# A change to a kernel

A Trainium2 kernel in raw Bass. Each change is traced through the code before it is run; then its result is given, and at the end why.

## The inputs

From the reference program:

~~~python
kernel_name = 'mk_gps_d2_gnn_r8_21a7ee'
~~~

The reference program's inputs, by name, type and shape:

~~~text
x: float32 [1250, 512]
src: int32 [20000]
dst: int32 [20000]
edge_attr_8: float32 [20000, 8]
L0_gnn_ln_g: float32 [512]
L0_gnn_ln_b: float32 [512]
L0_gnn_Wq: float32 [512, 512]
L0_gnn_bq: float32 [512]
L0_gnn_Wk: float32 [512, 512]
L0_gnn_bk: float32 [512]
L0_gnn_Wv: float32 [512, 512]
L0_gnn_bv: float32 [512]
L0_gnn_W1: float32 [512, 512]
L0_gnn_b1: float32 [512]
L0_gnn_W2: float32 [512, 512]
L0_gnn_b2: float32 [512]
L0_mix_Wqkv: float32 [1536, 512]
L0_mix_Wout: float32 [512, 512]
L0_mix_bout: float32 [512]
L0_ffn_Wg: float32 [512, 8]
L0_ffn_bg: float32 [8]
L0_ffn_W1: float32 [8, 512, 256]
L0_ffn_b1: float32 [8, 256]
L0_ffn_W2: float32 [8, 256, 512]
L0_ffn_b2: float32 [8, 512]
L1_gnn_W1l: float32 [512, 512]
L1_gnn_b1l: float32 [512]
L1_gnn_W1r: float32 [512, 512]
L1_gnn_W2l: float32 [512, 512]
L1_gnn_b2l: float32 [512]
L1_gnn_W2r: float32 [512, 512]
L1_gnn_ln1_w: float32 [512]
L1_gnn_ln1_b: float32 [512]
L1_gnn_ln2_w: float32 [512]
L1_gnn_ln2_b: float32 [512]
L1_mix_Wq: float32 [512, 512]
L1_mix_Wk: float32 [512, 512]
L1_mix_Wv: float32 [512, 512]
L1_mix_Wo: float32 [512, 512]
L1_mix_bo: float32 [512]
L1_mix_proj: float32 [266, 64]
L1_ffn_Wg: float32 [512, 16]
L1_ffn_bg: float32 [16]
L1_ffn_We: float32 [16, 512, 512]
L1_ffn_be: float32 [16, 512]
~~~

## The kernel

This version passes the check below. Parts that the changes do not touch are left out, as marked.

~~~python
from collections import namedtuple
from contextlib import ExitStack
import concourse.bass as bass
from concourse import mybir
import numpy as np
P = 128
N = 1250
D = 512
E = 20000
H = 8
HD = D // H
NT = 10
NP = NT * P
LAST = N - (NT - 1) * P
KC = D // P
# ... lines 16 to 19 left out
ST = 176
# ... lines 21 to 63 left out
class Build:
# ... lines 65 to 67 left out
    def over(self, name, new, shape, dt=F32, words=0):
        return self.nc.alloc_sbuf_tensor_at(f"s{self.stage}_{new}", shape, dt, offset=self.where[name] + 4 * words)
    def tools(self, ctx, sems):
        nc = self.nc
        self.stage = n = self.stage + 1
        def sb(name, shape, dt=F32):
            self.where[name] = -(-nc.sbuf_base // 32) * 32
            return ctx.enter_context(nc.sbuf_tensor(f"s{n}_{name}", shape, dt))
        ps = lambda name, shape, dt=F32: ctx.enter_context(nc.psum_tensor(f"s{n}_{name}", shape, dt))
        self.held = held = []
        ctx.callback(self.clear, held)
        s = namedtuple("Semaphores", sems)(*[self.semaphore(f"{n}_{self.stage}") for n in sems.split()])
        return sb, ps, s
# ... lines 81 to 84 left out
    def semaphore(self, name):
# ... lines 86 to 97 left out
    def take(self):
        n, k = self.n, len(self.banks)
        self.n += 1
        if n >= k:
            self.pe.wait_ge(self.free, n - k + 1)
        return self.banks[n % k]
    def done(self, ins):
        ins.then_inc(self.full, 1)
class Emptier:
    def __init__(self, eng, banks, full, free):
        self.eng, self.banks, self.full, self.free, self.n = eng, banks, full, free, 0
    def take(self):
        self.n += 1
        self.eng.wait_ge(self.full, self.n)
        return self.banks[(self.n - 1) % len(self.banks)]
    def done(self, ins):
        ins.then_inc(self.free, 1)
    def all_done(self):
        self.eng.wait_ge(self.free, self.n)
def product(nc, dst, lhs, rhs, first=True, last=True):
    for i, (x, y) in enumerate(zip(lhs, rhs)):
        ins = nc.tensor.matmul(dst, x, y, start=first and i == 0, stop=last and i == len(lhs) - 1)
    return ins
def product3(nc, dst, lh, ll, rh, rl):
    return product(nc, dst, lh + ll + lh, rh + rh + rl)
def tile(x, t):
    return [x[:, c, t * P:(t + 1) * P] for c in range(x.shape[1])]
def chunks(w, c0=0, cw=D):
    return [w[:, c, c0:c0 + cw] for c in range(w.shape[1])]
def transposes(nc, fill, rows, ident, t0, nt, c):
    dst = fill.take()
# ... lines 129 to 131 left out
class Norm:
# ... lines 133 to 135 left out
    def stats(self, link, rows, stats_sem):
# ... lines 137 to 156 left out
class RowNorm:
# ... lines 158 to 160 left out
    def stats(self, dve, link, rows, n):
# ... lines 162 to 181 left out
def prepare(b, top):
# ... lines 183 to 185 left out
    b.iota_h = psb("iota_h", [P, NP], F16)
# ... lines 187 to 191 left out
    b.R0 = psb("R0", [P, NT, D])
    b.xnT = psb("xnT", [P, KC, NP])
# ... lines 194 to 208 left out
    with ExitStack() as ctx:
        sb, ps, s = b.tools(ctx, "cst_in iota_in x_in ids_in ew_in gb_in zeroed stats roots root2 scaled xn tp tp_free onehot "
                                "chain_v counted offs_ps based pairs mm mm_free ids rec_ready pad_ready zero_in "
                                "pad_out kv_sb consts lnb")
        w_in = [b.semaphore(f"w_in{i}") for i in range(2)]
# ... lines 214 to 217 left out
        xn = xn_reg[:, :].rearrange("p (t d) -> p t d", t=NT)
# ... lines 219 to 233 left out
        before = sb("before", [EP, EP], BF16)
# ... lines 235 to 240 left out
        bank = [ps(f"bank{i}", [P, D]) for i in range(8)]
# ... lines 242 to 300 left out
            def take():
                n[0] += 1
                act.wait_ge(s.tp, n[0])
                return bank[(n[0] - 1) % 4]
# ... lines 305 to 444 left out
            def take():
                n[0] += 1
                if n[0] > 4:
                    pe.wait_ge(s.tp_free, n[0] - 4)
                return bank[(n[0] - 1) % 4]
# ... lines 450 to 508 left out
def linear_attention(b, top):
    nc, a, cst = b.nc, b.a, b.cst
    ident = cst[:, 0:128]
    with ExitStack() as ctx:
        sb, ps, s = b.tools(ctx, "fa fa_free fd fd_free kmax kexp qsub qexp qn v_in krow qT_in ctx_in cv ca "
                                "dst_oh dst_ps dst_sb deg_out deg_in degmax")
        w_in = [b.semaphore(f"mw_in{i}") for i in range(3)]
# ... lines 516 to 539 left out
        bank = [ps(f"bank{i}", [P, D]) for i in range(8)]
# ... lines 541 to 561 left out
        def _(pe):
# ... lines 563 to 569 left out
            def fill_d():
# ... lines 571 to 574 left out
                if n >= 4:
                    pe.wait_ge(s.fd_free, n - 3)
# ... lines 577 to 581 left out
            pe.wait_ge(w_in[1], 16)
            for m in range(KC):
                for c0, cw in CH:
# ... lines 585 to 588 left out
                    last.then_inc(s.fa, 1)
# ... lines 590 to 594 left out
            pe.wait_ge(w_in[0], 16)
            pe.wait_ge(w_in[2], 16)
# ... lines 597 to 599 left out
            for m in range(KC):
                pe.wait_ge(s.kexp, m + 1)
                for t0, nt in GRP:
# ... lines 603 to 605 left out
                    last.then_inc(s.fa, 1)
            for t0, nt in GRP:
                pe.wait_ge(s.qn, t0 + nt)
                for m in range(KC):
# ... lines 610 to 612 left out
                    last.then_inc(s.fa, 1)
            pe.wait_ge(s.v_in, NT)
            pe.wait_ge(s.krow, 3 * KC)
            for m in range(KC):
# ... lines 617 to 620 left out
                last.then_inc(s.fd, 1)
            pe.wait_ge(s.qT_in, 3 * KC)
            for m in range(KC):
                pe.wait_ge(s.ctx_in, m + 1)
                for c0, cw in CH:
                    dst = fill_a()
                    nc.tensor.matmul(dst[:, 0:cw], cx[:, m, :], qT[:, m, c0:c0 + cw], start=True, stop=True).then_inc(s.fa, 1)
# ... lines 628 to 630 left out
        def _(act):
            n = [0]
            def empty(out, shape, sem):
                act.wait_ge(s.fa, n[0] + 1)
# ... lines 635 to 638 left out
                nc.scalar.activation(out, src, ACT.Copy).then_inc(s.fa_free, 1)
# ... lines 640 to 651 left out
            act.wait_ge(s.fa_free, n[0])
# ... lines 653 to 656 left out
            act.wait_ge(s.fa_free, n[0])
# ... lines 658 to 661 left out
            act.wait_ge(s.fa_free, n[0])
# ... lines 663 to 666 left out
            act.wait_ge(s.fa_free, n[0])
        @block.vector
        def _(dve):
# ... lines 670 to 682 left out
            nc.vector.tensor_tensor(oh_lo[:EP, :, :], hilo[:, 1, :].unsqueeze(2).broadcast_to([EP, ET, LB]),
                                    cst[:EP, 128:128 + LB].unsqueeze(1).broadcast_to([EP, ET, LB]),
                                    ALU.is_equal).then_inc(s.dst_oh, 1)
            for m in range(KC):
                dve.wait_ge(s.fa_free, 3 * (m + 1))
# ... lines 688 to 698 left out
            for t in range(NT):
                dve.wait_ge(s.fd, t + 1)
                link(nc.vector.tensor_reduce(hm[:, t, 0, :], heads(bank[4 + t % 4][:, :]), AX.X, ALU.max))
                nc.vector.tensor_tensor(heads(q[:, t, :]), heads(bank[4 + t % 4][:, :]), each(hm[:, t, 0, :]),
                                        ALU.subtract).then_inc(s.qsub, 1)
                dve.wait_ge(s.qsub, t + 1)
                dve.sem_inc(s.fd_free, 1)
# ... lines 706 to 710 left out
            for m in range(KC):
                dve.wait_ge(s.fd, NT + m + 1)
# ... lines 713 to 730 left out
def edge_scores(b, top):
    nc, a = b.nc, b.a
    psb, _, _ = b.tools(top, "")
    b.AT = psb("AT", [P, NT, NP], F32R)
    b.AT_dram = nc.dram_tensor("AT_dram", (P, NT, NP), F32).ap()
    b.vals = psb("vals", [P, NT, D])
    b.den = psb("den", [P, NT, 3 * H])
# ... lines 738 to 743 left out
    b.recs = psb("recs", [P, ST, RW])
# ... lines 745 to 748 left out
    with ExitStack() as ctx:
        sb, ps, s = b.tools(ctx, "loaded q_in qh ql identb zeroed ids idsT dist away ohT qe prod red wv_in vs vs_free v_sb")
# ... lines 751 to 759 left out
        kbuf = [sb(f"kbuf{i}", [P, D]) if i % 2 else b.over("AT", f"kbuf{i}", [P, D], F32, AT_V + 3 * D + i // 2 * D) for i in range(KB)]
# ... lines 761 to 769 left out
        recs, W, cst = b.recs, b.W, b.cst
# ... lines 771 to 774 left out
        def _(sp):
            sp.dma_start(recs[:, :, :], b.rec_dram.rearrange("(p t) w -> p t w", p=P)).then_inc(s.loaded, 16)
# ... lines 777 to 799 left out
        def _(act):
            def high(j):
                act.wait_ge(s.q_in, 16 * (j + 1))
                nc.scalar.activation(qh[:, j, :], q_rows[:, j, :], ACT.Copy).then_inc(s.qh, 1)
# ... lines 804 to 812 left out
            for k, n in ((0, P), (1, TILES - P)):
                act.wait_ge(s.ids, k + 1)
                nc.scalar.activation(idsT[k][0:n, :], psD[k][0:n, 0:P], ACT.Copy).then_inc(s.idsT, 1)
# ... lines 816 to 821 left out
        def _(dve):
# ... lines 823 to 826 left out
            def low(j):
                dve.wait_ge(s.qh, j + 1)
                nc.vector.tensor_tensor(ql[:, j, :], q_rows[:, j, :], qh[:, j, :], ALU.subtract).then_inc(s.ql, 1)
# ... lines 830 to 865 left out
        def _(pe):
# ... lines 867 to 870 left out
            for k, n in ((0, P), (1, TILES - P)):
                nc.tensor.transpose(psD[k][0:n, 0:P], recs[:, k * P:k * P + n, 0], cst[:, 0:128]).then_inc(s.ids, 1)
# ... lines 873 to 904 left out
def edge_softmax(b, top):
    nc, cst = b.nc, b.cst
    G = ST // 16
    with ExitStack() as ctx:
        sb, ps, s = b.tools(ctx, "c srep_s tpw tps evac ends sel selc carried squared minus back spread tb fin less fw fw_free row1")
# ... lines 910 to 914 left out
        T = sb("T", [P, G, P])
# ... lines 916 to 925 left out
        bank = [ps(f"sb{i}", [P, D]) for i in range(8)]
        W, recs = b.W, b.recs
# ... lines 928 to 937 left out
        def _(dve):
            link = chain(dve, s.c)
            v = nc.vector
            v.tensor_copy(srep[:, :, :, :], recs[:, 0:ST, 3].rearrange("p (t g) -> p g t", t=16).unsqueeze(2).broadcast_to([P, G, H, 16])).then_inc(s.srep_s, 1)
# ... lines 942 to 985 left out
            def subtract(n):
                g0, g1 = third(n)
                dve.wait_ge(s.fin, n + 1)
                v.tensor_tensor(by_group(g0, g1), Wg[:, g0:g1, :, :].rearrange("p g h t -> p t (g h)"),
                                bank[3 + n][:, 0:(g1 - g0) * P].rearrange("p (x t) -> p t x", t=16), ALU.subtract).then_inc(s.less, 1)
# ... lines 991 to 1000 left out
        def _(pe):
# ... lines 1002 to 1014 left out
            def fold(m):
                dst = fw.take()
                lhs = chunks(b.w1T, m * P, P) if m < KC else [b1[:, c, :] for c in range(KC)]
                fw.done(product(nc, dst[:, :], lhs, chunks(b.w2)))
# ... lines 1019 to 1036 left out
        def _(act):
            for which, dst in ((0, flat(Ft)), (1, Wt)):
                for n in range(3):
                    w = (min(4 * n + 4, G) - 4 * n) * P
                    act.wait_ge(s.tps, 3 * which + n + 1)
                    nc.scalar.activation(dst[:, 4 * n * P:4 * n * P + w], bank[3 * which + n][:, 0:w], ACT.Copy).then_inc(s.evac, 1)
            fw = Emptier(act, bank[6:8], s.fw, s.fw_free)
            def folded(out):
                src = fw.take()
                fw.done(nc.scalar.activation(out, src[:, :], ACT.Copy))
            act.wait_ge(s.evac, 3)
            act.wait_ge(s.selc, 1)
            nc.scalar.activation(Y[:, 2:4, :].rearrange("h q (t g) -> h q t g", t=16),
                                 bank[1][:H, 0:16 * 2 * G].rearrange("h (t q g) -> h q t g", t=16, q=2), ACT.Copy).then_inc(s.carried, 1)
            for q, e in ((0, 0), (1, P - 1)):
# ... lines 1052 to 1055 left out
                nc.scalar.activation(M[q][:, :, :], M[q][:, :, :], ACT.Copy, scale=-BIG).then_inc(s.minus, 1)
# ... lines 1057 to 1062 left out
            folded(b.w12[:, 3, :])
            folded(b.b12[:, :])
            act.wait_ge(s.tpw, 3)
def edge_sums(b, top):
    nc = b.nc
    with ExitStack() as ctx:
        sb, ps, s = b.tools(ctx, "zeroed made0 made1 oh0 oh1 used ready kept counts rounded stored split cv")
        VB = 8
        arrived = [b.semaphore(f"v_in{i}") for i in range(VB)]
        made, oh_s = (s.made0, s.made1), (s.oh0, s.oh1)
        ohf = [sb(f"ohf{i}", [P, P]) for i in range(2)]
        ohb = [sb(f"ohb{i}", [P, P], BF16) for i in range(2)]
        ohd = [sb(f"ohd{i}", [P, NP], BF16) for i in range(2)]
        vw = [sb(f"vw{i}", [P, D]) for i in range(2)]
        vbuf = [sb(f"vbuf{i}", [P, D]) for i in range(VB)]
        W3 = sb("W3", [P, ST, 3 * H], BF16)
        rest = sb("rest", [P, ST, H])
        zeros = sb("zeros", [P, D])
        A32 = [sb(f"A32_{i}", [P, NP]) for i in range(2)]
        acc = ps("acc", [P, 2, 4, D])
        WIDE = (512, 512, 256 + 3 * H, D)
        recs, W = b.recs, b.W
        PART = ST // 8
        block = ctx.enter_context(nc.Block())
# ... lines 1087 to 1093 left out
        def _(pool):
            for t in range(TILES):
                if t >= VB:
                    pool.wait_ge(made[t % 2], (t - VB) // 2 + 1)
                nc.gpsimd.indirect_dma_start(out=vbuf[t % VB][:, :], out_offset=None, in_=b.v_dram,
                                             in_offset=bass.IndirectOffsetOnAxis(ap=recs[:, t, 2:3].bitcast(I32), axis=0)
                                             ).then_inc(arrived[t % VB], 16)
        @block.vector
        def _(dve):
            link = chain(dve, s.cv)
            nc.vector.memset(zeros[:, :], 0.0).then_inc(s.zeroed, 1)
            def split(k):
                part = slice(k * PART, (k + 1) * PART)
                link(nc.vector.tensor_copy(W3[:, part, 0:H], W[:, part, :]))
                link(nc.vector.tensor_tensor(rest[:, part, :], W[:, part, :], W3[:, part, 0:H], ALU.subtract))
                link(nc.vector.tensor_copy(W3[:, part, H:2 * H], rest[:, part, :]))
                nc.vector.tensor_tensor(W3[:, part, 2 * H:3 * H], rest[:, part, :], W3[:, part, H:2 * H],
                                        ALU.subtract).then_inc(s.split, 1)
                dve.wait_ge(s.split, k + 1)
            for t in range(TILES):
                i, u = t % 2, t // 2
                if t % PART == 0:
                    split(t // PART)
                if t >= 2:
                    dve.wait_ge(s.used, t - 1)
                nc.vector.tensor_scalar(ohb[i][:, :], b.iota_h[:, 0:P], recs[:, t, 0:1], None, ALU.is_equal)
                nc.vector.tensor_scalar(ohd[i][:, :], b.iota_h[:, :], recs[:, t, 1:2], None, ALU.is_equal)
                nc.vector.tensor_scalar(ohf[i][:, :], b.cst[:, 128:256], recs[:, t, 0:1], None, ALU.is_equal).then_inc(oh_s[i], 1)
                dve.wait_ge(arrived[t % VB], 16 * (t // VB + 1))
                nc.vector.tensor_tensor(vw[i][:, :].rearrange("p (h d) -> p h d", h=H),
                                        vbuf[t % VB][:, :].rearrange("p (h d) -> p h d", h=H),
                                        W[:, t, :].unsqueeze(2).broadcast_to([P, H, HD]), ALU.mult).then_inc(made[i], 1)
        @block.tensor
        def _(pe):
            for t, g in groups_of(b, pe):
                i, u = t % 2, t // 2
                into = lambda k, w: acc[:, bass.ds(g & 1, 1), k, 0:w].rearrange("p s w -> p (s w)") if t else acc[:, 0, k, 0:w]
                pe.wait_ge(s.ready, g + 1)
                pe.wait_ge(oh_s[i], u + 1)
                for k, (c0, cw) in enumerate(CH):
                    nc.tensor.matmul(into(k, cw), ohb[i][:, :], ohd[i][:, c0:c0 + cw], start=False, stop=False, skip_group_check=True)
                den = acc[:, bass.ds(g & 1, 1), 2, 256:256 + 3 * H].rearrange("p s w -> p (s w)") if t else acc[:, 0, 2, 256:256 + 3 * H]
                nc.tensor.matmul(den, ohb[i][:, :], W3[:, t, :], start=False, stop=False, skip_group_check=True)
                pe.wait_ge(made[i], u + 1)
                nc.tensor.matmul(into(3, D), ohf[i][:, :], vw[i][:, :], start=False, stop=False, skip_group_check=True).then_inc(s.used, 1)
        @block.scalar
        def _(act):
            def clear(j):
                for k, w in enumerate(WIDE):
                    last = nc.scalar.activation(acc[:, j % 2, k, 0:w], zeros[:, 0:w], ACT.Copy)
                last.then_inc(s.ready, 1)
            act.wait_ge(s.zeroed, 1)
            clear(0)
            clear(1)
            for j in range(NT):
# ... lines 1149 to 1157 left out
                for out, src in ((b.vals[:, j, :], pV), (b.den[:, j, :], pA[:, 2, 256:256 + 3 * H])):
                    nc.scalar.activation(out, src, ACT.Copy).then_inc(s.kept, 1)
                for k, (c0, cw) in enumerate(CH):
                    nc.scalar.activation(A32[j % 2][:, c0:c0 + cw], pA[:, k, 0:cw], ACT.Copy).then_inc(s.counts, 1)
# ... lines 1162 to 1166 left out
                nc.scalar.activation(b.AT[:, j, :], A32[j % 2][:, :], ACT.Copy).then_inc(s.rounded, 1)
# ... lines 1168 to 1170 left out
def attention_out(b, top):
# ... lines 1172 to 1174 left out
    psb, _, _ = b.tools(b.route, "")
# ... lines 1176 to 1181 left out
    b.x_in = [b.semaphore(f"x_in{i}") for i in range(4)]
    with ExitStack() as ctx:
        sb, ps, s = b.tools(ctx, "fa fa_free fd fd_free lg lg_free pf pf_free w_in b_in g_in normed biased stats sd scaled xf cv cp "
# ... lines 1185 to 1192 left out
        ix8, two, mp = sb("ix8", [P, 8], U32), sb("two", [P, NT, 2, EXP0]), sb("mp", [P, 2, EXP0])
# ... lines 1194 to 1199 left out
        b.pos, b.best = b.over("den", "pos", [P, NT, 2], I32), b.over("den", "best", [P, NT, 2], F32, 24)
        b.comb = b.over("den", "comb", [P, NT, EXP0], F32, 48)
        NB = BLOCKS + 1
        at_lane = b.over("vals", "at_lane", [P, 2 * NT, P], BF16)
        at_block = b.over("vals", "at_block", [P, 2 * NT, 2, NB], BF16, 3 * D)
        in_block = b.over("vals", "in_block", [P, 2 * NT, NB], BF16, 3 * D + 560)
        pick = b.over("vals", "pick", [P, 2 * NT, EXP0], BF16, 3 * D + 840)
        of_b = b.over("vals", "of_b", [P, 2, NB], F32, 3 * D + 920)
        per_b = b.over("vals", "per_b", [P, NB, EXP0], F32, 5 * D)
        total = b.over("vals", "total", [P, 2, NT], F32, 5 * D + 224)
        packed = sb("packed", [P, 4])
        norm = RowNorm(nc, sb, "x1", s.stats, s.sd, s.scaled)
        bank = [ps(f"bank{i}", [P, D]) for i in range(8)]
        lgb, pfb = bank[5:7], bank[7]
        vals, R0, mixT = b.vals, b.R0, b.xnT
# ... lines 1215 to 1218 left out
        def _(sp):
            sp.dma_start(wo[:, :, :], row_chunks(a["L0_mix_WoutT"])).then_inc(s.w_in, 16)
# ... lines 1221 to 1228 left out
            for t in range(NT):
                if t == NT - 1:
                    sp.wait_ge(s.fd, NT)
# ... lines 1232 to 1234 left out
                sp.dma_start(b.x_rows[t * P:(t + 1) * P, :], vals[:, t, :]).then_inc(s.kept if t < 6 else s.stored, 16)
        @block.gpsimd
        def _(pool):
# ... lines 1238 to 1241 left out
            for t in range(NT):
                nc.gpsimd.tensor_tensor(R0[:, t, :], R0[:, t, :], bias[:, 0, :], ALU.add).then_inc(s.biased, 1)
# ... lines 1244 to 1249 left out
        def _(dve):
# ... lines 1251 to 1274 left out
            def choose(t):
# ... lines 1276 to 1281 left out
                v.tensor_scalar(lgs[:, t, :], lg[:, :], top8[:, t, 0:1], None, ALU.subtract).then_inc(s.shifted, 1)
# ... lines 1283 to 1289 left out
                else:
                    v.tensor_tensor(both[:, t, :], two[:, t, 0, :], two[:, t, 1, :], ALU.add).then_inc(s.sums, 1)
# ... lines 1292 to 1374 left out
        def _(act):
# ... lines 1376 to 1381 left out
            for t in range(NT + 2):
                if t + 2 < NT:
                    if t:
                        act.wait_ge(s.fd, t)
# ... lines 1386 to 1390 left out
                if 1 <= t <= NT:
                    norm.apply(act, vals[:, t - 1, :], R0[:, t - 1, :], t - 1).then_inc(s.xf, 1)
# ... lines 1393 to 1398 left out
        def _(pe):
            fa = Filler(pe, bank[:3], s.fa, s.fa_free)
            fd = Filler(pe, bank[3:5], s.fd, s.fd_free)
# ... lines 1402 to 1408 left out
            def logits(t):
                pe.wait_ge(s.fa_free, xt[t])
                if t >= 2:
                    pe.wait_ge(s.lg_free, t - 1)
                product(nc, lgb[t % 2][:, 0:EXP0], tile(mixT, t), chunks(wg, 0, EXP0)).then_inc(s.lg, 1)
# ... lines 1414 to 1423 left out
            pe.wait_ge(s.w_in, 16)
            pe.wait_ge(s.g_in, 32)
            for t in range(NT + 3):
                if t < NT:
                    dst = fd.take()
                    product(nc, dst[:, :], tile(mixT, t), chunks(wo), last=False)
                    pe.wait_ge(s.fa_free, at[t])
# ... lines 1431 to 1457 left out
def experts0(b, top):
    nc, cst = b.nc, b.cst
    ident = cst[:, 0:128]
    with ExitStack() as ctx:
        sb, ps, s = b.tools(ctx, "xt xts hid hb gel ht hts sec ysb")
# ... lines 1463 to 1465 left out
        over = lambda name, shape, words: b.over("xnT", name, shape, F32, words)
# ... lines 1467 to 1470 left out
        hT = [over(f"hT{i}", [P, 2, P], 7 * D + i * HID0) for i in range(2)]
        xg = [b.vals[:, i, :] for i in range(XB)]
        bank = [ps(f"bank{i}", [P, D]) for i in range(8)]
# ... lines 1474 to 1489 left out
        def _(pe):
# ... lines 1491 to 1503 left out
            def hidden(k):
                of[k] = expert_of(pe, words, regs, k)
                pe.wait_ge(s.xts, k + 1)
                if k >= 2:
                    pe.wait_ge(s.hb, k - 1)
# ... lines 1509 to 1520 left out
            def second(k):
# ... lines 1522 to 1524 left out
                for m in range(2):
                    last = nc.tensor.matmul(secb[k % 2][:, :], hT[k % 2][:, m, :],
# ... lines 1527 to 1543 left out
        def _(act):
            def turned_x(k):
# ... lines 1546 to 1548 left out
                nc.scalar.activation(xT[k % 2][:, :, :], xTb[k % 2][:, :].rearrange("p (c n) -> p c n", c=KC), ACT.Copy).then_inc(s.xts, 1)
            def gelu(k):
                act.wait_ge(s.hb, k + 1)
# ... lines 1552 to 1554 left out
            def turned_h(k):
# ... lines 1556 to 1558 left out
                nc.scalar.activation(hT[k % 2][:, :, :], hTb[k % 2][:, 0:HID0].rearrange("p (c n) -> p c n", c=2), ACT.Copy).then_inc(s.hts, 1)
# ... lines 1560 to 1569 left out
        def _(dve):
# ... lines 1571 to 1576 left out
            def biased(k):
# ... lines 1578 to 1581 left out
                v.tensor_tensor(pre[k % 2][:, :], hidb[k % 2][:, 0:HID0], b.b1[:, bass.ds(e, 1), :].rearrange("p e n -> p (e n)"),
                                ALU.add).then_inc(s.hb, 1)
# ... lines 1584 to 1589 left out
                if k >= YB:
                    dve.wait_ge(y_out[k % YB], 16 * (k // YB))
                v.tensor_copy(y[k % YB][:, :], secb[k % 2][:, :]).then_inc(s.ysb, 1)
            for r in regs:
                dve.free_register(r)
    b.route.close()
    b.fold.close()
def sage(b, top):
    nc, a, cst = b.nc, b.a, b.cst
    ident = cst[:, 0:128]
    with ExitStack() as ctx:
        sb, ps, s = b.tools(ctx, "fa fa_free fy fy_half fy_free fd fd_free stats sd scaled xn z_in hn hw hb h1 cv  "
                                "mid at_in w_in b_in lnv_in x3a b2_in cbt cbs bb bbs acc")
        wl, wr = sb("wl", [P, KC, D]), sb("wr", [P, KC, D])
        vec = sb("vec", [P, 3, D])
        h = sb("h", [P, NT, D])
        y_hi, y_lo = sb("y_hi", [P, NT, D], F32R), sb("y_lo", [P, NT, D], F32R)
        hT = [sb(f"hT{i}", [P, KC, P]) for i in range(2)]
        rdeg = sb("rdeg", [P, NT])
        norm = RowNorm(nc, sb, "n", s.stats, s.sd, s.scaled)
        bank = [ps(f"bank{i}", [P, D]) for i in range(8)]
        R0, xn, xnT, AT = b.R0, b.vals, b.xnT, b.AT
        GB = 4
        g_in = [b.semaphore(f"g_in{i}") for i in range(GB)]
        yg = [h[:, 6 + i, :] for i in range(GB)]
        b2 = b.over("y_lo", "b2", [EXP0, D], F32, 6 * D)
        combT = b.over("y_lo", "combT", [EXP0, NP], F32, 7 * D)
        A32 = b.over("AT", "A32", [P, NT, NP])
        VEC = (("L1_gnn_b1l", "L1_gnn_ln1_w", "L1_gnn_ln1_b"), ("L1_gnn_b2l", "L1_gnn_ln2_w", "L1_gnn_ln2_b"))
        block = ctx.enter_context(nc.Block())
        @block.sync
        def _(sp):
            sp.dma_start(b2[:, :], a["L0_ffn_b2"]).then_inc(s.b2_in, 16)
# ... lines 1623 to 1625 left out
            for i in range(2):
                if i:
                    sp.wait_ge(s.z_in, NT)
                sp.dma_start(wl[:, :, :], row_chunks(a[f"L1_gnn_W{i + 1}lT"])).then_inc(s.w_in, 16)
                sp.dma_start(wr[:, :, :], row_chunks(a[f"L1_gnn_W{i + 1}rT"])).then_inc(s.w_in, 16)
                sp.dma_start(vec[:, 0, :], bcast(a[VEC[i][0]])).then_inc(s.b_in, 16)
                if i:
                    sp.wait_ge(s.h1, NT)
# ... lines 1634 to 1636 left out
        def _(pe):
            fa = Filler(pe, bank[:2], s.fa, s.fa_free)
            fy = Filler(pe, bank[2:4], s.fy, s.fy_free)
            fd = Filler(pe, bank[4:6], s.fd, s.fd_free)
            few = pe.value_load(b.few[0:1, 0:1], min_val=0, max_val=1)
            for n, (t0, nt) in enumerate(GRP):
# ... lines 1643 to 1647 left out
            pe.wait_ge(s.cbs, 3)
            pe.wait_ge(s.b2_in, 16)
            def expert_bias(t):
                if t >= 2:
                    pe.wait_ge(s.bbs, t - 1)
                nc.tensor.matmul(bank[6 + t % 2][:, :], combT[:, t * P:(t + 1) * P], b2[:, :], start=True, stop=True).then_inc(s.bb, 1)
            expert_bias(0)
            expert_bias(1)
            for layer, rows in ((0, xn), (1, h)):
                for t in range(NT + 1):
                    if t == 1:
                        pe.wait_ge(s.w_in, 32 * (layer + 1))
                    if layer == 0 and t + 2 < NT:
                        expert_bias(t + 2)
                    if t < NT:
                        pe.wait_ge((s.xn, s.h1)[layer], t + 1)
                        dst = fa.take()
                        for c in range(KC):
                            last = nc.tensor.transpose(dst[:, c * P:(c + 1) * P], rows[:, t, c * P:(c + 1) * P], ident)
                        fa.done(last)
                    if t:
                        u = t - 1
                        pe.wait_ge(s.fa_free, layer * NT + u + 1)
                        x = tile(xnT, u) if layer == 0 else [hT[u % 2][:, c, :] for c in range(KC)]
                        dst = fy.take()
                        fy.done(product(nc, dst[:, :], x, chunks(wl)))
                        dst = fd.take()
                        fd.done(product(nc, dst[:, :], x, chunks(wr)))
                pe.wait_ge(s.fy_free, NT * (layer + 1))
                n = fd.n
                for yes, A, dt in ((1, AT, F32R), (0, A32, F32)):
                    fd.n = n
                    with pe.If(few == yes):
                        if not yes:
                            pe.wait_ge(s.at_in, 16)
                        for t in range(NT):
                            dst = fd.take()
                            fd.done(product(nc, dst[:, :], [A[:, k, t * P:(t + 1) * P] for k in range(NT) for _ in range(2)],
                                            [y[:, k, :].bitcast(dt) for k in range(NT) for y in (y_hi, y_lo)]))
        @block.scalar
        def _(act):
            fa = Emptier(act, bank[:2], s.fa, s.fa_free)
            fy = Emptier(act, bank[2:4], s.fy, s.fy_half)
            def rows_in(layer, t):
                src = fa.take()
                if layer:
                    if t >= 2:
                        act.wait_ge(s.fd, NT * 2 + t - 1)
                    out = hT[t % 2][:, :, :]
                else:
                    out = xnT[:, :, t * P:(t + 1) * P]
                fa.done(nc.scalar.activation(out, src[:, :].rearrange("p (c n) -> p c n", c=KC), ACT.Copy))
            def y_high(t):
                src = fy.take()
                fy.done(nc.scalar.activation(y_hi[:, t, :], src[:, :], ACT.Copy))
            for t in range(NT + 3):
                if t < NT:
                    norm.root(act, t)
                if 1 <= t <= NT:
                    norm.apply(act, xn[:, t - 1, :], R0[:, t - 1, :], t - 1).then_inc(s.xn, 1)
                if 2 <= t <= NT + 1:
                    rows_in(0, t - 2)
                if t >= 3:
                    y_high(t - 3)
            for layer, rows in ((0, h), (1, xn)):
                if layer:
                    for t in range(NT + 1):
                        if t < NT:
                            rows_in(1, t)
                        if t:
                            y_high(t - 1)
                for t in range(NT + 1):
                    if t < NT:
                        norm.root(act, NT * (layer + 1) + t)
                    if t:
                        norm.apply(act, rows[:, t - 1, :], rows[:, t - 1, :], NT * (layer + 1) + t - 1).then_inc(s.hn, 1)
        @block.vector
        def _(dve):
            v = nc.vector
            link = chain(dve, s.cv)
            fy = Emptier(dve, bank[2:4], s.fy_half, s.fy_free)
            fd = Emptier(dve, bank[4:6], s.fd, s.fd_free)
            link(v.tensor_scalar(rdeg[:, :], b.deg[:, :], 1.0, None, ALU.max))
            link(v.reciprocal(rdeg[:, :], rdeg[:, :]))
            def y_low_and_z(layer, t):
                src = fy.take()
                fy.done(v.tensor_tensor(y_lo[:, t, :], src[:, :], y_hi[:, t, :], ALU.subtract))
                if t == 0:
                    dve.wait_ge(s.b_in, 16 * (layer + 1))
                src = fd.take()
                fd.done(v.tensor_tensor((h, xn)[layer][:, t, :], src[:, :], vec[:, 0, :], ALU.add))
                dve.wait_ge(s.fd_free, fd.n)
                dve.sem_inc(s.z_in, 1)
            for n, (t0, nt) in enumerate(GRP):
                dve.wait_ge(s.cbt, n + 1)
                v.tensor_copy(combT[:, t0 * P:(t0 + nt) * P], bank[6 + n % 2][:EXP0, 0:nt * P]).then_inc(s.cbs, 1)
            def expert_sums(t):
                for k in range(2):
# ... lines 1746 to 1749 left out
                    v.scalar_tensor_tensor(out=R0[:, t, :], in0=yg[n % GB], scalar=b.best[:, t, k:k + 1], in1=R0[:, t, :],
                                           op0=ALU.mult, op1=ALU.add).then_inc(s.acc, 1)
                dve.wait_ge(s.bb, t + 1)
                dve.wait_ge(s.acc, 2 * t + 2)
                v.tensor_tensor(R0[:, t, :], R0[:, t, :], bank[6 + t % 2][:, :], ALU.add).then_inc(s.bbs, 1)
                dve.wait_ge(s.bbs, t + 1)
            for t in range(NT + 3):
                if t < NT:
                    expert_sums(t)
                    norm.stats(dve, link, R0[:, t, :], t)
                if 1 <= t <= NT:
                    norm.scales(dve, link, t - 1)
                if t >= 3:
                    y_low_and_z(0, t - 3)
            for layer, out in ((0, h), (1, xn)):
                if layer:
                    for t in range(NT):
                        y_low_and_z(1, t)
                dve.wait_ge(s.lnv_in, 32 * (layer + 1))
                for t in range(NT + 3):
                    if t < NT:
                        src = fd.take()
                        fd.done(v.scalar_tensor_tensor(out=out[:, t, :], in0=src[:, :], scalar=rdeg[:, t:t + 1], in1=out[:, t, :],
                                                       op0=ALU.mult, op1=ALU.add))
                        fd.all_done()
                        norm.stats(dve, link, out[:, t, :], NT * (layer + 1) + t)
                    if 1 <= t <= NT:
                        norm.scales(dve, link, NT * (layer + 1) + t - 1)
                    if 2 <= t <= NT + 1:
                        dve.wait_ge(s.hn, layer * NT + t - 1)
                        v.tensor_tensor(out[:, t - 2, :], out[:, t - 2, :], vec[:, 1, :], ALU.mult).then_inc(s.hw, 1)
                    if t >= 3 and layer == 0:
                        dve.wait_ge(s.hb, t - 2)
                        v.scalar_tensor_tensor(out=h[:, t - 3, :], in0=h[:, t - 3, :], scalar=0.0, in1=xn[:, t - 3, :],
                                               op0=ALU.max, op1=ALU.add).then_inc(s.h1, 1)
        @block.gpsimd
        def _(pool):
# ... lines 1787 to 1792 left out
            for layer, out in ((0, h), (1, xn)):
                pool.wait_ge(s.lnv_in, 32 * (layer + 1))
                for t in range(NT + 1):
                    if t < NT:
                        pool.wait_ge(s.hw, layer * NT + t + 1)
                        nc.gpsimd.tensor_tensor(out[:, t, :], out[:, t, :], vec[:, 2, :], ALU.add).then_inc(s.hb, 1)
                    if t:
                        u = t - 1
                        pool.wait_ge((s.h1, s.hb)[layer], layer * NT + u + 1)
                        if layer:
                            pool.wait_ge(s.mid, u + 1)
                        nc.gpsimd.tensor_tensor(R0[:, u, :], R0[:, u, :], out[:, u, :], ALU.add).then_inc((s.mid, s.x3a)[layer], 1)
def performer(b, top):
# ... lines 1806 to 1810 left out
    with ExitStack() as ctx:
        sb, ps, s = b.tools(ctx, "xh xl w_in whs wls p_in p_zero ones_in bo biased cv "
                                "fs fs_free fk fk_free sqs sq_used dg_free qin "
                                "km km_free gm gx gx_free kbias ek ek_free ekb ctx_in ct ct_free kb_ps kb_in "
                                "dq dq_free kmx qbias rden scaled tq tq_free used oq_half oq_free fo fo_free o_in scr")
        T = [P, KC, NP]
        kf = b.over("AT", "kf", T, F32)
        wst = b.over("AT", "wst", [P, KC, D], F32, 2 * KC * NP)
        xh, xl = b.over("vals", "xh", T, F32R), b.over("xnT", "xl", T, F32R)
# ... lines 1820 to 1824 left out
        heads_of = lambda x, cw, i: x[:cw, 12 * i:12 * i + 12, :].rearrange("p (q b) d -> p q b d", b=3)[:, :, 0:3:2, :]
        placed = lambda x, cw, i, h: x[:cw, 12 * i + 3 * (h // 2) + h % 2:12 * i + 3 * (h // 2) + h % 2 + 2, :].rearrange("p b d -> p (b d)")
# ... lines 1827 to 1829 left out
        WH, WL = ([b.over(r, f"{n}{i}", [P, KC, D], F32R) for i, r in enumerate(rs)]
# ... lines 1831 to 1836 left out
        kmax, kb, qmax, qb, den, rd = (sb(n, [P, NT, H]) for n in ("kmax", "kb", "qmax", "qb", "den", "rd"))
# ... lines 1838 to 1841 left out
        bo = b.over("AT", "bo", [P, D], F32, 2 * KC * NP + KC * D)
        bank = [ps(f"bank{i}", [P, D]) for i in range(8)]
        R0 = b.R0
# ... lines 1845 to 1848 left out
        def _(sp):
            W = ("L1_mix_Wv", "L1_mix_Wk", "L1_mix_Wq", "L1_mix_Wo")
# ... lines 1851 to 1853 left out
            for i in range(4):
                if i:
                    sp.wait_ge(s.wls, i)
                sp.dma_start(wst[:, :, :], row_chunks(a[W[i]])).then_inc(s.w_in, 16)
# ... lines 1858 to 1860 left out
        def _(pool):
            g = nc.gpsimd
            g.memset(pj[:, :, :], 0.0).then_inc(s.p_zero, 1)
            def split(i):
                pool.wait_ge(s.w_in, 16 * (i + 1))
                g.tensor_copy(WH[i][:, :, :], wst[:, :, :]).then_inc(s.whs, 1)
                pool.wait_ge(s.whs, i + 1)
                g.tensor_tensor(WL[i][:, :, :], wst[:, :, :], WH[i][:, :, :], ALU.subtract).then_inc(s.wls, 1)
# ... lines 1869 to 1871 left out
            for t in range(NT):
                g.tensor_tensor(R0[:, t, :], R0[:, t, :], bo[:, :], ALU.add).then_inc(s.biased, 1)
            pool.wait_ge(s.used, 2 * NT)
            split(2)
            for k, (t0, nt, h) in enumerate(GH):
                for t in range(nt):
                    if t == 0:
                        pool.wait_ge(s.rden, k + 1)
                    g.tensor_scalar(eq[k % 3][:, t, :], eq[k % 3][:, t, :], EPS, rd[:, t0 + t, h:h + 1], ALU.add,
                                    ALU.mult).then_inc(s.scaled, 1)
# ... lines 1882 to 1890 left out
        def _(pe):
# ... lines 1892 to 1913 left out
            pe.wait_ge(s.xl, len(CH))
# ... lines 1915 to 1982 left out
            for k in range(len(GH) + 3):
# ... lines 1984 to 1995 left out
                if 2 <= k < len(GH) + 2:
                    t0, nt, h = GH[k - 2]
                    nq += nt
                    pe.wait_ge(s.scaled, nq)
# ... lines 2000 to 2011 left out
        def _(act):
            f = nc.scalar.activation
            for c0, cw in CH:
                f(xh[:, :, c0:c0 + cw], b.xnT[:, :, c0:c0 + cw], ACT.Copy).then_inc(s.xh, 1)
# ... lines 2016 to 2019 left out
            def transposed(nsq):
                for k in range(KC * len(CH)):
# ... lines 2022 to 2025 left out
                    f(sq[k % 2][:, 0:cw], src[:, 0:cw], ACT.Square, scale=NORM).then_inc(s.sqs, 1)
# ... lines 2027 to 2030 left out
            for r in range(2):
# ... lines 2032 to 2039 left out
                for h in range(4):
                    f(cT[:VW, 4 * r + h, :], bank[4 + h][:VW, 0:M], ACT.Copy).then_inc(s.ctx_in, 1)
# ... lines 2042 to 2052 left out
            for k in range(len(GH) + 3):
# ... lines 2054 to 2061 left out
                if k >= 3:
                    t0, nt, h = GH[k - 3]
                    if h % 2:
                        act.wait_ge(s.used, 2 * NT + k - 2)
                        f(xh[:, h // 2, t0 * P:(t0 + nt) * P], bank[6 + ((k - 3) // 2) % 2][:, 0:nt * P], ACT.Copy).then_inc(s.oq_half, 1)
# ... lines 2067 to 2074 left out
        def _(dve):
# ... lines 2076 to 2082 left out
            for i, (c0, cw) in enumerate(CH):
                dve.wait_ge(s.xh, i + 1)
                v.tensor_tensor(xl[:, :, c0:c0 + cw], b.xnT[:, :, c0:c0 + cw], xh[:, :, c0:c0 + cw], ALU.subtract).then_inc(s.xl, 1)
# ... lines 2086 to 2106 left out
            v.tensor_scalar(kb[:, :, :], diag[:, 0, :, :], -1.0, g1[:, 1:2], ALU.mult, ALU.subtract).then_inc(s.kbias, 1)
# ... lines 2108 to 2118 left out
            for k in range(len(GH) + 3):
                if 1 <= k <= len(GH):
# ... lines 2121 to 2123 left out
                    for t in range(nt):
                        if before - nt + t:
                            dve.wait_ge(s.scr, before - nt + t)
                        v.scalar_tensor_tensor(out=scratch[:, :], in0=eq[(k - 1) % 3][:, t, :], scalar=EPS, in1=ks[:, h, :],
                                               op0=ALU.add, op1=ALU.mult, accum_out=den[:, t0 + t, h:h + 1]).then_inc(s.scr, 1)
                    dve.wait_ge(s.scr, before)
                    v.reciprocal(rd[:, t0:t0 + nt, h:h + 1], den[:, t0:t0 + nt, h:h + 1]).then_inc(s.rden, 1)
                if k < len(GH):
                    t0, nt, h = GH[k]
                    for t in range(t0, t0 + nt):
# ... lines 2134 to 2137 left out
                        v.tensor_tensor(qb[:, t, h:h + 1], qmax[:, t, h:h + 1], diag[:, 1, t, h:h + 1], ALU.subtract).then_inc(s.qbias, 1)
# ... lines 2139 to 2150 left out
def expert1(b, top):
    nc, a, cst = b.nc, b.a, b.cst
    ident = cst[:, 0:128]
    with ExitStack() as ctx:
        sb, ps, s = b.tools(ctx, "fa fa_free fd fd_free g_in stats sd scaled xf xfT_in mean sc ex idx we_in be_in gate "
# ... lines 2156 to 2165 left out
        bank = [ps(f"bank{i}", [P, D]) for i in range(8)]
        R0, xfT, xf = b.R0, b.xnT, b.vals
# ... lines 2168 to 2184 left out
        def _(pe):
            fa = Filler(pe, bank[:4], s.fa, s.fa_free)
            fd = Filler(pe, bank[4:], s.fd, s.fd_free)
# ... lines 2188 to 2203 left out
        def _(act):
            full = Emptier(act, bank[:4], s.fa, s.fa_free)
            norm.root(act, s.stats, 1, s.sd)
            act.wait_ge(s.scaled, 1)
            for t in range(NT):
                norm.apply(xf, R0, t).then_inc(s.xf, 1)
# ... lines 2210 to 2282 left out
~~~

## The check

Each version is built for the chip and then run in the instruction-level simulator with its race detector on. The run must end, and the outputs must be finite and agree with the reference within bounds. A version can fail by a data race, a semaphore race, a deadlock, NaN or inf, wrong values, a read of memory that it has not written, or a refusal by the build. The simulator fills memory that was never written with NaN and refuses most reads of bytes that still belong to an earlier tile.

## Change 1, to the kernel above

~~~diff
--- before.py
+++ after.py
@@ -1598,17 +1598,20 @@
     nc, a, cst = b.nc, b.a, b.cst
     ident = cst[:, 0:128]
     with ExitStack() as ctx:
-        sb, ps, s = b.tools(ctx, "fa fa_free fy fy_half fy_free fd fd_free stats sd scaled xn z_in hn hw hb h1 cv  "
+        sb, ps, s = b.tools(ctx, "fa fa_half fa_free wh wp fy fy_half fy_free fd fd_free stats sd scaled xn z_in hn hw hb h1 cv  "
                                 "mid at_in w_in b_in lnv_in x3a b2_in cbt cbs bb bbs acc")
         wl, wr = sb("wl", [P, KC, D]), sb("wr", [P, KC, D])
         vec = sb("vec", [P, 3, D])
         h = sb("h", [P, NT, D])
         y_hi, y_lo = sb("y_hi", [P, NT, D], F32R), sb("y_lo", [P, NT, D], F32R)
-        hT = [sb(f"hT{i}", [P, KC, P]) for i in range(2)]
+        xh = [sb(f"xh{i}", [P, KC, P], F32R) for i in range(2)]
+        xl = [b.over("xnT", f"xl{i}", [P, KC, P], F32R, 2 * KC * D + i * D) for i in range(2)]
+        low = [b.over(n, n + "_low", [P, KC, D], F32R) for n in ("wl", "wr")]
+        high = [b.over("xnT", f"high{i}", [P, KC, D], F32R, i * KC * D) for i in range(2)]
         rdeg = sb("rdeg", [P, NT])
         norm = RowNorm(nc, sb, "n", s.stats, s.sd, s.scaled)
         bank = [ps(f"bank{i}", [P, D]) for i in range(8)]
-        R0, xn, xnT, AT = b.R0, b.vals, b.xnT, b.AT
+        R0, xn, AT = b.R0, b.vals, b.AT
         GB = 4
         g_in = [b.semaphore(f"g_in{i}") for i in range(GB)]
         yg = [h[:, 6 + i, :] for i in range(GB)]
@@ -1656,7 +1659,7 @@
             for layer, rows in ((0, xn), (1, h)):
                 for t in range(NT + 1):
                     if t == 1:
-                        pe.wait_ge(s.w_in, 32 * (layer + 1))
+                        pe.wait_ge(s.wp, 2 * (layer + 1))
                     if layer == 0 and t + 2 < NT:
                         expert_bias(t + 2)
                     if t < NT:
@@ -1668,11 +1671,11 @@
                     if t:
                         u = t - 1
                         pe.wait_ge(s.fa_free, layer * NT + u + 1)
-                        x = tile(xnT, u) if layer == 0 else [hT[u % 2][:, c, :] for c in range(KC)]
+                        hs, ls = chunks(xh[u % 2], 0, P), chunks(xl[u % 2], 0, P)
                         dst = fy.take()
-                        fy.done(product(nc, dst[:, :], x, chunks(wl)))
+                        fy.done(product3(nc, dst[:, :], hs, ls, chunks(high[0]), chunks(low[0])))
                         dst = fd.take()
-                        fd.done(product(nc, dst[:, :], x, chunks(wr)))
+                        fd.done(product3(nc, dst[:, :], hs, ls, chunks(high[1]), chunks(low[1])))
                 pe.wait_ge(s.fy_free, NT * (layer + 1))
                 n = fd.n
                 for yes, A, dt in ((1, AT, F32R), (0, A32, F32)):
@@ -1686,21 +1689,23 @@
                                             [y[:, k, :].bitcast(dt) for k in range(NT) for y in (y_hi, y_lo)]))
         @block.scalar
         def _(act):
-            fa = Emptier(act, bank[:2], s.fa, s.fa_free)
+            fa = Emptier(act, bank[:2], s.fa, s.fa_half)
             fy = Emptier(act, bank[2:4], s.fy, s.fy_half)
             def rows_in(layer, t):
                 src = fa.take()
-                if layer:
-                    if t >= 2:
-                        act.wait_ge(s.fd, NT * 2 + t - 1)
-                    out = hT[t % 2][:, :, :]
-                else:
-                    out = xnT[:, :, t * P:(t + 1) * P]
-                fa.done(nc.scalar.activation(out, src[:, :].rearrange("p (c n) -> p c n", c=KC), ACT.Copy))
+                if t >= 2:
+                    act.wait_ge(s.fd, NT * 2 * layer + t - 1)
+                fa.done(nc.scalar.activation(xh[t % 2][:, :, :], src[:, :].rearrange("p (c n) -> p c n", c=KC), ACT.Copy))
             def y_high(t):
                 src = fy.take()
                 fy.done(nc.scalar.activation(y_hi[:, t, :], src[:, :], ACT.Copy))
+            def weights_high(layer):
+                for i, w in enumerate((wl, wr)):
+                    act.wait_ge(s.w_in, 32 * layer + 32)
+                    nc.scalar.activation(high[i][:, :, :], w[:, :, :], ACT.Copy).then_inc(s.wh, 1)
             for t in range(NT + 3):
+                if t == 2:
+                    weights_high(0)
                 if t < NT:
                     norm.root(act, t)
                 if 1 <= t <= NT:
@@ -1712,6 +1717,8 @@
             for layer, rows in ((0, h), (1, xn)):
                 if layer:
                     for t in range(NT + 1):
+                        if t == 1:
+                            weights_high(1)
                         if t < NT:
                             rows_in(1, t)
                         if t:
@@ -1729,6 +1736,14 @@
             fd = Emptier(dve, bank[4:6], s.fd, s.fd_free)
             link(v.tensor_scalar(rdeg[:, :], b.deg[:, :], 1.0, None, ALU.max))
             link(v.reciprocal(rdeg[:, :], rdeg[:, :]))
+            fa = Emptier(dve, bank[:2], s.fa_half, s.fa_free)
+            def weights_low(layer):
+                for i, w in enumerate((wl, wr)):
+                    dve.wait_ge(s.wh, 2 * layer + i + 1)
+                    v.tensor_tensor(low[i][:, :, :], w[:, :, :], high[i][:, :, :], ALU.subtract).then_inc(s.wp, 1)
+            def rows_low(t):
+                src = fa.take()
+                fa.done(v.tensor_tensor(xl[t % 2][:, :, :], src[:, :].rearrange("p (c n) -> p c n", c=KC), xh[t % 2][:, :, :], ALU.subtract))
             def y_low_and_z(layer, t):
                 src = fy.take()
                 fy.done(v.tensor_tensor(y_lo[:, t, :], src[:, :], y_hi[:, t, :], ALU.subtract))
@@ -1759,11 +1774,19 @@
                     norm.stats(dve, link, R0[:, t, :], t)
                 if 1 <= t <= NT:
                     norm.scales(dve, link, t - 1)
+                if t == 2:
+                    weights_low(0)
+                if 2 <= t <= NT + 1:
+                    rows_low(t - 2)
                 if t >= 3:
                     y_low_and_z(0, t - 3)
             for layer, out in ((0, h), (1, xn)):
                 if layer:
+                    rows_low(0)
+                    weights_low(1)
                     for t in range(NT):
+                        if t + 1 < NT:
+                            rows_low(t + 1)
                         y_low_and_z(1, t)
                 dve.wait_ge(s.lnv_in, 32 * (layer + 1))
                 for t in range(NT + 3):
~~~

### Trace

1. The hunks in order, all in `sage`.
- Semaphores `fa_half`, `wh`, `wp` are added.
- `hT` (2 x 2 KiB) becomes `xh` (2 x 2 KiB, F32R). `xl`, `high` are laid over `xnT`, and `low` over `wl` and `wr`. The local `xnT` goes.
- PE waits on `wp`, not `w_in`. Two `product` calls become `product3` on `xh`, `xl`, `high`, `low`.
- ACT: `fa` Emptier now raises `fa_half`. `rows_in` writes `xh` for both layers. `weights_high` is added at t == 2 (layer 0) and t == 1 (layer 1).
- DVE: a new `fa` Emptier from `fa_half` to `fa_free`, with `weights_low`, `rows_low` and their calls.

2. Extents in `xnT`: [P, 4, 1280] is 5120 words. `high0` takes 0..2047 and `high1` 2048..4095. `xl0` starts at 2*4*512 = 4096 and ends at 4607; `xl1` takes 4608..5119. They are disjoint and end exactly at 5120. `low` has the shape of `wl`. The new `sb` total equals the old one. No overlap or overrun arises here.

3. Operands. `product3` builds lhs `hs+ls+hs` against `high+high+low`, 12 matmuls, all F32R, stationary 128 columns and moving 512, so one bank. `rows_low` has one PSUM input (`src`) and one SBUF input (`xh`), which fits the Trainium skill's PSUM page: at most one tensor input of a VectorE instruction may come from PSUM. The SBUF outputs and inputs all start at partition 0. In-place `low[i] = w - high[i]` reads and writes the same element positions at the same size. These close.

4. Does the wait on `wp` deadlock layer 0? PE issues `expert_bias(0)` and `(1)`, then at t=0 `expert_bias(2)` after `bbs` >= 1, then transposes of row tile 0 after `xn` >= 1. At t=1 it waits `wp` >= 2 before `expert_bias(3)`. DVE reaches `weights_low(0)` at its t=2, after `expert_sums(2)`, which needs `bb` >= 3, already supplied at PE t=0. It then needs `wh` >= 1 and 2. ACT issues `weights_high(0)` at the top of its t=2, before `norm.root(act, 2)`, and needs only `w_in` >= 32. So `wp` reaches 2. `rows_low(0)` needs `fa_half` >= 1: ACT's t=2 gives it after `fa` >= 1 from PE t=0. Then `fa_free` = 1 and PE runs product 0. DVE t=3 needs `bb` >= 4, issued at PE t=1 just after the `wp` wait. Closed.

5. Middle trip, t=4 on ACT: `rows_in(0, 2)` waits `fa` >= 3 and `fd` >= 1, then writes `xh[0]`. `fd` = 1 is product 0's last matmul, which follows the PE wait `fa_free` >= 1. Both readers of the old `xh[0]`, PE and `rows_low(0)`, are therefore finished. `rows_low(2)` overwrites `xl[0]` only after `fa_half` >= 3, which inherits that `fd` wait. The last trip, `rows_in(0, 9)`, waits `fd` >= 8, product 7. PE refills a `fa` bank after `fa_free`, now raised by DVE, and DVE reads after `fa_half`. ACT and DVE never share the bank at one time. Closed.

6. Reload of weights. DVE raises `z_in` after each y_low_and_z, past `fd_free`. At `z_in` >= 10 all ten products reading `low` are done, so the DMA into `wl` and `wr` cannot pass a PE read. `w_in` then goes to 64; `weights_high(1)` waits `32 * 1 + 32` = 64, both DMAs complete, so partial completion counts cannot satisfy it. ACT writes `high` in layer 1 after `rows_in(1, 0)` waited `fa` >= 11; the Trainium skill's tensor engine page has matmuls completing in program order, so layer 0's products are done. DVE writes `low` after `wh` >= 3 and 4. Closed.

7. Layer 1 progress. PE transposes tile 0, then waits `wp` >= 4. ACT does `rows_in(1,0)`, then `weights_high(1)`, `rows_in(1,1)`. DVE does `rows_low(0)`, `weights_low(1)`, `rows_low(1)`, `y_low_and_z(1,0)`. PE after `wp` transposes tile 1 (`fa` = 12), feeding `rows_in(1,1)`, then runs product 0 after `fa_free` >= 11. At t=2 ACT waits `fd` >= 21, which is product 0 after 10 products and 10 aggregates of layer 0. At t=9 it waits `fd` >= 28, product 7. Nothing waits on a later item. Closed.

8. What of the removed write? The old layer 0 line was `out = xnT[:, :, t * P:(t + 1) * P]`, so all ten tiles of the transposed normalised rows were left in `b.xnT`. Does anything after `sage` read them? `performer` begins on ACT with `for c0, cw in CH: f(xh[:, :, c0:c0 + cw], b.xnT[:, :, c0:c0 + cw], ACT.Copy).then_inc(s.xh, 1)` with no wait before it. DVE follows with `b.xnT[...] - xh[...]` into `xl`. Here `xh` is an overlay of `vals`, and `b.xnT` is the input.

9. Could another writer fill `b.xnT` in between? `experts0` lays `hT` over `xnT` and precedes `sage`, since `sage` consumes its expert outputs through `yg` and `best`. `performer` lays `kf` over `AT`, which `sage` still reads, so it follows `sage`. Its semaphore list has no norm statistics, and its first ACT instructions are the copies from `b.xnT`. Neither could left-out `sage` lines write through the local `xnT`, for that name is gone. The printed code therefore leaves `sage` as the source that `performer` relied on, and that source has been removed.

10. Contents at the read: words 0..4095 hold rounded L1 `W2l` and `W2r` weights; 4096..5119 hold `xl` of tiles 8 and 9 of layer 1, small residuals. The whole 5120 words were written, by ACT and DVE, so no never-written NaN appears. The values are finite. The bytes belong to deliberately aliased allocations rather than to a pool slot, so a refusal is less likely than a silent read.

11. Effect. `performer` computes V, K and Q from weight numbers instead of the normalised node features. The attention features subtract a maximum and add EPS, so they should stay finite, and the result goes into the residual `R0`. The layer 1 mixing output is unrelated to the reference, far beyond rounding.

12. Weighing: the handshakes of `fa_half`, `wh`, `wp` and both weight reloads close, and sizes and operands close. One fault is certain on every schedule: `high` and `xl` occupy `b.xnT`, and its transposed rows, still needed by `performer`, are no longer stored. The forecast is a run that ends with finite, wrong outputs. A complaint about aliased data is the lesser possibility.

Verdict before the run: it gives wrong values (chance of passing: 4 in 100).

### Result

The version read memory that it had not written, or went out of bounds.

~~~text
RuntimeError: Attempt to read data for sbuf tensor s1_xnT (id: 14) accessed memory that's potentially conflicting with
  - s14_xl0_22548 (line 69, 
~~~

## Trying a fix

Steps 8 and 9 found it: `s1_xnT` (id 14) is `b.xnT`, and `s14_xl0_22548` is `sage`'s overlay, so the read is refused rather than wrong. The message is cut there. The normalised rows must return to `b.xnT`: kept in DRAM, reloaded into spent `h`, transposed again.

~~~diff
--- before.py
+++ after.py
@@ -1600,5 +1600,5 @@
     with ExitStack() as ctx:
         sb, ps, s = b.tools(ctx, "fa fa_half fa_free wh wp fy fy_half fy_free fd fd_free stats sd scaled xn z_in hn hw hb h1 cv  "
-                                "mid at_in w_in b_in lnv_in x3a b2_in cbt cbs bb bbs acc")
+                                "mid at_in w_in b_in lnv_in x3a b2_in cbt cbs bb bbs acc x_kept x_back xr xr_free")
         wl, wr = sb("wl", [P, KC, D]), sb("wr", [P, KC, D])
         vec = sb("vec", [P, 3, D])
@@ -1616,4 +1616,5 @@
         g_in = [b.semaphore(f"g_in{i}") for i in range(GB)]
         yg = [h[:, 6 + i, :] for i in range(GB)]
+        xn_kept = nc.dram_tensor("xn_kept", (P, NT, D), F32).ap()
         b2 = b.over("y_lo", "b2", [EXP0, D], F32, 6 * D)
         combT = b.over("y_lo", "combT", [EXP0, NP], F32, 7 * D)
@@ -1630,4 +1631,6 @@
                 if i:
                     sp.wait_ge(s.z_in, NT)
+                    sp.wait_ge(s.xn, NT)
+                    sp.dma_start(xn_kept[:, :, :], xn[:, :, :]).then_inc(s.x_kept, 16)
                 sp.dma_start(wl[:, :, :], row_chunks(a[f"L1_gnn_W{i + 1}lT"])).then_inc(s.w_in, 16)
                 sp.dma_start(wr[:, :, :], row_chunks(a[f"L1_gnn_W{i + 1}rT"])).then_inc(s.w_in, 16)
@@ -1635,4 +1638,8 @@
                 if i:
                     sp.wait_ge(s.h1, NT)
+                    sp.wait_ge(s.x_kept, 16)
+                    sp.wait_ge(s.mid, NT)
+                    sp.wait_ge(s.fa, 2 * NT)
+                    sp.dma_start(h[:, :, :], xn_kept[:, :, :]).then_inc(s.x_back, 16)
                 for j in (1, 2):
                     sp.dma_start(vec[:, j, :], bcast(a[VEC[i][j]])).then_inc(s.lnv_in, 16)
@@ -1688,4 +1695,12 @@
                             fd.done(product(nc, dst[:, :], [A[:, k, t * P:(t + 1) * P] for k in range(NT) for _ in range(2)],
                                             [y[:, k, :].bitcast(dt) for k in range(NT) for y in (y_hi, y_lo)]))
+            fx = Filler(pe, bank[6:8], s.xr, s.xr_free)
+            pe.wait_ge(s.bbs, NT)
+            pe.wait_ge(s.x_back, 16)
+            for t in range(NT):
+                dst = fx.take()
+                for c in range(KC):
+                    last = nc.tensor.transpose(dst[:, c * P:(c + 1) * P], h[:, t, c * P:(c + 1) * P], ident)
+                fx.done(last)
         @block.scalar
         def _(act):
@@ -1729,4 +1744,9 @@
                     if t:
                         norm.apply(act, rows[:, t - 1, :], rows[:, t - 1, :], NT * (layer + 1) + t - 1).then_inc(s.hn, 1)
+            fx = Emptier(act, bank[6:8], s.xr, s.xr_free)
+            for t in range(NT):
+                src = fx.take()
+                fx.done(nc.scalar.activation(b.xnT[:, :, t * P:(t + 1) * P], src[:, :].rearrange("p (c n) -> p c n", c=KC), ACT.Copy))
+            fx.all_done()
         @block.vector
         def _(dve):
@@ -1785,4 +1805,5 @@
                     rows_low(0)
                     weights_low(1)
+                    dve.wait_ge(s.x_kept, 16)
                     for t in range(NT):
                         if t + 1 < NT:
~~~

`xn` is stored before layer 1 overwrites it. `h` is reloaded after its Pool and PE readers finish. All 5120 words of `b.xnT` are rewritten after the products, and `xr_free` reaches 10 before ACT leaves. No SBUF is added. The reload's waits on SP need nothing from the layer-norm loads behind them. Remaining risks are four more semaphores, the DRAM tensor, and a numerical or later fault that the refused read hid. Chance of passing: 80 in 100.

The patched version passed the check.

The run confirms that `performer` gets usable rows and that the split products agree with the bounds; the patched version was not run on a chip. The patch cures the fault and keeps the whole change. Its waits on `s.xn` and `s.bbs` repeat order already there. The layer 1 layer-norm loads, which stood behind the wait on `s.h1`, now also wait for `s.x_kept`, `s.mid` and `s.fa`; the listing leaves these loads out, but the patch's hunk prints them.

## Why change 1 failed

The deciding rule, from the statement of the check, is that most reads of bytes still belonging to an earlier tile are refused, here `performer`'s copy from `b.xnT`; finite contents do not excuse it. Before the change, layer 0's `out = xnT[:, :, t * P:(t + 1) * P]` refilled the buffer under its own name. On a chip, by the code, `performer` would take rounded weights and residuals for node features: wrong values, not run.

The trace in hindsight. Steps 8 and 9 reached the cause. Step 10 went wrong with "a refusal is less likely than a silent read": it assumed that deliberate aliasing excuses a stale owner. It had itself listed `high` and `xl` as the last writers of all 5120 words, while the read uses the name `b.xnT`; together these give the refusal before any output is compared. Step 12 repeated the error by ranking finite, wrong outputs first. Step 11 describes what a chip would likely compute, not what the simulator meets first. The handshakes that steps 4 to 7 closed are kept in the patched version, which passed.

To carry over. When a change lays scratch over a long-lived buffer, follow the buffer's own name into the later stages: what they read must be stored again after the scratch is last written and read. Under this check, most reads by the old name of bytes last written by an overlay's name are refused before any value is compared; a store by the old name in between, as in the patch, makes the read legal.
